# Recommendation tower: embedding lookup, pairwise feature products, three-layer top network

A Trainium2 kernel in raw Bass, and a series of changes to it. Each change is traced through the code, then its result is given.

The kernel handles 512 samples as four tiles of 128. Eleven small tables are looked up on the tensor engine by one-hot matmuls with each table split into `upper_sb` and `lower_sb`, and fifteen other tables are gathered by indirect DMA into `emb` and transposed through `turn_ps`; all features land in `embT`. `gram` forms the feature products of each sample in `gram_ps`, `take_gram` and `merge` collect them in `z_sb`, and `layer1` to `layer3` run the top network, mostly in `mlp_ps`. The list `STEPS` fixes the program order on the tensor, scalar and vector engines, and `PACE` spaces the gathers. Counting semaphores order every hand-over between engines and every reuse of a buffer or PSUM bank.

## The inputs

The reference program's inputs, by name, type and shape:

~~~text
r_bottom_output: float32 [512, 128]
ids: int32 [512, 26]
tbl_0: float32 [125000, 128]
tbl_1: float32 [1000, 128]
tbl_2: float32 [1000, 128]
tbl_3: float32 [1000, 128]
tbl_4: float32 [1250, 128]
tbl_5: float32 [1000, 128]
tbl_6: float32 [12500, 128]
tbl_7: float32 [1000, 128]
tbl_8: float32 [12500, 128]
tbl_9: float32 [1250, 128]
tbl_10: float32 [1250, 128]
tbl_11: float32 [1250, 128]
tbl_12: float32 [12500, 128]
tbl_13: float32 [12500, 128]
tbl_14: float32 [12500, 128]
tbl_15: float32 [12500, 128]
tbl_16: float32 [1000, 128]
tbl_17: float32 [1250, 128]
tbl_18: float32 [1000, 128]
tbl_19: float32 [1000, 128]
tbl_20: float32 [1000, 128]
tbl_21: float32 [12500, 128]
tbl_22: float32 [1000, 128]
tbl_23: float32 [12500, 128]
tbl_24: float32 [1250, 128]
tbl_25: float32 [1250, 128]
W_top1: float32 [479, 512]
b_top1: float32 [512]
W_top2: float32 [512, 256]
b_top2: float32 [256]
W_top3: float32 [256, 1]
~~~

## The kernel

This version passes the check below.

~~~python
import concourse.bass as bass
from concourse import mybir
from contextlib import ExitStack
P = 128
B = 512
T = B // P
D = 128
NF = 27
FP = 32
NJ = 4
Q = P // NJ
HALF = NF // 2 + 1
NBLK = 3
H1, H2 = 512, 256
C1, C2 = H1 // P, H2 // P
ONEHOT = [1, 2, 3, 5, 7, 16, 18, 19, 20, 22, 24]
GATHER = [f for f in range(26) if f not in ONEHOT]
NO = len(ONEHOT)
NG = len(GATHER)
CUT = NBLK * 4
TURN_SLOTS = [*range(1, CUT), *range(HALF, HALF + NG + 1 - CUT)]
HOT_SLOTS = [CUT, CUT + 1, NF - 2, NF - 1, *range(HALF + NG + 1 - CUT, NF - 2)]
SLOTS = [0] + [None] * (NF - 1)
for _n, _s in enumerate(TURN_SLOTS):
    SLOTS[_s] = GATHER[_n] + 1
for _n, _s in enumerate(HOT_SLOTS):
    SLOTS[_s] = ONEHOT[_n] + 1
ROWS = [*range(NF), CUT, CUT + 1, NF - 1, NF - 1, CUT + 1]
PAIR_ROWS = {0: [(CUT, 2, (0, 1)), (NF, 2, (0, 1)), (NF + 4, 1, (1,))], 1: [(NF - 2, 2, (0, 1)), (NF + 2, 2, (1, 1))]}
COPIES = {1: (0, 0), 2: (0, 1), 3: (1, 0), 4: (0, 2), 6: (1, 1)}
OP = 125
ORS = [8] * 10 + [10]
OR = max(ORS)
HALF_OF = [r // 2 for r in ORS]
BEFORE = [sum(ORS[:i]) for i in range(NO + 1)]
NPAIRS = (NO + 1) // 2
TB = 4
_cuts = [0, TB, 2 * TB, CUT - 1, NG - 1, NG]
BATCHES = list(zip(_cuts[:-1], _cuts[1:]))
NBT = len(BATCHES)
PACE = {4 + 3 * n: ("hot", n) for n in range(1, NO + 1)}
PACE.update({42: ("gram", 1), 43: ("gram", 2), 45: ("gram", 3), 47: ("gram", 4), 49: ("l1", 1), 51: ("l1", 2),
             53: ("l2", 1), 54: ("gram", 5), 56: ("l1", 3), 58: ("l1", 4)})
NBANK = 2
NTBL = 3
NPAIR = 3
WARM = 20
GH = 16
NH = Q // GH
GB = GH // 2
GW = HALF
def steps():
    hot = [("hot", i) for i in range(NO)]
    turn = [[("turn", t, n) for n in range(NBT)] for t in range(T)]
    gram = [[("gram", t, h) for h in range(NH)] for t in range(T)]
    l1 = [[("l1", t, g) for g in range(2)] for t in range(T)]
    l2 = [[("l2", t, m) for m in range(C2)] for t in range(T)]
    merge, l3 = ([(layer, t) for t in range(T)] for layer in ("merge", "l3"))
    early = turn[0] + turn[1]
    out = hot[:3]
    for n, x in enumerate(hot[3:]):
        out += early[n:n + 1] + [x]
    out += early[NO - 3:]
    out += [gram[0][0], turn[2][0], gram[0][1], merge[0], gram[1][0], turn[2][1], turn[2][2], gram[1][1], merge[1]]
    out += [l1[0][0], turn[2][3], l1[0][1], turn[2][4], ("bottom", 1), *l2[0], gram[2][0], l3[0]]
    out += [l1[1][0], turn[3][0], l1[1][1], gram[2][1], merge[2], turn[3][1], *l2[1], turn[3][2], ("bottom", 2), l3[1]]
    out += [l1[2][0], turn[3][3], l1[2][1], turn[3][4], ("bottom", 3)]
    return out + [*gram[3], merge[3], ("rest", T - 1), *l2[2], ("last", T - 1), l3[2], *l2[3], l3[3]]
STEPS = steps()
L1_ENDS = [("l1", t, 1) for t in range(T - 1)] + [("last", T - 1)]
TURNS = [x for x in STEPS if x[0] == "turn"]
TAKERS = ["act" if x[1] < 2 or x[2] != 3 else "dve" for x in TURNS]
def column(s, row):
    if row < NF:
        c = s if s < row < s + HALF else s + HALF
        return c if c != row else None
    if row < NF + 3:
        return s if ROWS[row] == NF - 1 else s + HALF
    if s == 0:
        return CUT
    return CUT + 1 if s == 1 and ROWS[row] == NF - 1 else None
def pair_place():
    places = []
    for a in range(4):
        for b in range(NBLK):
            for row in range(FP):
                c = column(4 * b + a, row)
                if c is not None:
                    i, j = sorted((SLOTS[ROWS[row]], SLOTS[c]))
                    places.append((FP * a + row, b, i * NF - i * (i + 1) // 2 + j - i - 1))
    return places
def tower(nc, bottom, ids, ids_t, tbls, hot_tbls, w1p, w1b, w2, small, out):
    fp32, fp32r, bf16, i32 = (mybir.dt.float32, mybir.dt.float32r, mybir.dt.bfloat16, mybir.dt.int32)
    ALU = mybir.AluOpType
    ACT = mybir.ActivationFunctionType
    ctx = ExitStack()
    with ctx:
        def sb(name, shape, dt=fp32):
            return ctx.enter_context(nc.sbuf_tensor(name, shape, dt))
        def ps(name, shape):
            return ctx.enter_context(nc.psum_tensor(name, shape, fp32))
        def sem(name):
            return ctx.enter_context(nc.semaphore(name))
        ident = sb("ident", [P, P])
        ids_sb = sb("ids_sb", [P, T, 26], i32)
        emb = sb("emb", [P, 2, NG, D])
        bot_sb = sb("bot_sb", [P, T, P])
        embT = sb("embT", [P, T, Q, NJ, FP])
        z_sb = sb("z_sb", [P, 2, 2, NBLK + 1, NJ, Q])
        place_i = sb("place_i", [P, NBLK + 1, NJ, Q], i32)
        far = sb("far", [P, NBLK, NJ, Q])
        row_no = sb("row_no", [P, NJ, Q])
        main_row = sb("main_row", [P, 1])
        other = sb("other", [P, NBLK, NJ, Q], i32)
        corner = sb("corner", [P, NJ, Q], i32)
        w1p_sb = sb("w1p_sb", [P, NBLK, H1])
        w1b_sb = sb("w1b_sb", [P, H1])
        w2_sb = sb("w2_sb", [P, C1, H2])
        small_sb = sb("small_sb", [P, C1 + 2 * C2])
        b1_sb = small_sb[:, 0:C1]
        b2_sb = small_sb[:, C1:C1 + C2]
        w3_sb = small_sb[:, C1 + C2:]
        h1_sb = sb("h1_sb", [P, C1, P])
        h2_sb = sb("h2_sb", [P, C2, P])
        y_sb = sb("y_sb", [P, T])
        warm_sb = sb("warm_sb", [P, B], bf16)
        row_i = sb("row_i", [P, 2, OR], i32)
        row_f = sb("row_f", [P, 2, OR])
        tbl_sb = sb("tbl_sb", [P, NTBL, OR, D])
        upper_sb = sb("upper_sb", [P, 2, OR, D], fp32r)
        lower_sb = sb("lower_sb", [P, 2, OR, D], fp32r)
        ids_bc = sb("ids_bc", [P, NTBL, 2, B], i32)
        hot = sb("hot", [P, 2, OR, B], fp32r)
        turn_ps = [ps(f"turn_ps{i}", [P, TB * P]) for i in range(NBANK)]
        gram_ps = [ps(f"gram_ps{h}", [P, 2, B]) for h in range(NH)]
        mlp_ps = ps("mlp_ps", [P, 2, B])
        pair_ps = [*gram_ps, mlp_ps]
        h1_pair = [mlp_ps[:, c // 2, c % 2 * P:(c % 2 + 1) * P] for c in range(C1)]
        h1_last = [mlp_ps[:, 0, 0:P], turn_ps[0][:, 0:P], turn_ps[1][:, 0:P], gram_ps[0][:, 0, 0:P]]
        h2_pair = [mlp_ps[:, 1, m * P:(m + 1) * P] for m in range(C2)]
        h2_last = [mlp_ps[:, m, 0:P] for m in range(C2)]
        y_ps = mlp_ps[:, 1, 3 * P:3 * P + 1]
        ids_in = sem("ids_in")
        bottom_in = sem("bottom_in")
        bottom_out = sem("bottom_out")
        w1_in, w2_in, small_in = sem("w1_in"), sem("w2_in"), sem("small_in")
        tbl_in = [sem(f"tbl_in{i}") for i in range(NTBL)]
        first_in = sem("first_in")
        idbc_in = [sem(f"idbc_in{i}") for i in range(NTBL)]
        gathered = [[sem(f"gathered{t}_{n}") for n in range(NBT)] for t in range(T)]
        const_set = sem("const_set")
        ident_zero = sem("ident_zero")
        place_set = sem("place_set")
        row_ready = sem("row_ready")
        less_ready = sem("less_ready")
        upper_ready = sem("upper_ready")
        lower_ready = sem("lower_ready")
        hot_ready = sem("hot_ready")
        warm_ready = sem("warm_ready")
        place_ready = sem("place_ready")
        other_ready = sem("other_ready")
        merged = sem("merged")
        z_rest_ready = sem("z_rest_ready")
        z0_ready = sem("z0_ready")
        turn_done = sem("turn_done")
        hot_done = sem("hot_done")
        hot_out = [sem(f"hot_out{n}") for n in range(NPAIR)]
        turn_out = {"act": sem("turn_out_act"), "dve": sem("turn_out_dve")}
        gram_done = sem("gram_done")
        gram_out = {"act": sem("gram_out_act"), "dve": sem("gram_out_dve")}
        l1_done, l2_done, l3_done = sem("l1_done"), sem("l2_done"), sem("l3_done")
        h1_ready = {"act": sem("h1_act"), "dve": sem("h1_dve")}
        h2_ready = sem("h2_ready")
        y_out = sem("y_out")
        stored = sem("stored")
        block = ctx.enter_context(nc.Block())
        def wait_copied(eng, bank, whole=True):
            n = len(range(bank, NPAIRS, NPAIR))
            eng.wait_ge(hot_out[bank], n + (whole and (NPAIRS - 1) % NPAIR == bank))
        def wait_turned(eng, u):
            e = TAKERS[u]
            eng.wait_ge(turn_out[e], sum(TAKERS[v] == e for v in range(u + 1)))
        def wait_features(eng, t):
            last = TURNS.index(("turn", t, NBT - 1))
            for e in ("act", "dve"):
                n = sum(TAKERS[v] == e for v in range(last + 1))
                if n:
                    eng.wait_ge(turn_out[e], n)
            if t == 0:
                for bank in range(NPAIR):
                    wait_copied(eng, bank, whole=False)
                eng.wait_ge(bottom_out, 1)
        def take_turn(eng, copy, x):
            u = TURNS.index(x)
            s0, s1 = BATCHES[x[2]]
            eng.wait_ge(turn_done, u + 1)
            src = turn_ps[u % NBANK][:, 0:(s1 - s0) * P].rearrange("p (s j q) -> p j q s", s=s1 - s0, j=NJ)
            first = TURN_SLOTS[s0]
            dst = embT[:, x[1], :, :, first:first + s1 - s0].rearrange("p q j s -> p j q s")
            copy(dst, src).then_inc(turn_out[TAKERS[u]], 1)
        def take_gram(eng, copy, t, h, quadrants, who):
            eng.wait_ge(gram_done, t * NH + h + 1)
            if h == 0 and t >= 2:
                eng.wait_ge(l1_done, 2 * (t - 1))
            for j in quadrants:
                for a in range(4):
                    nb = NBLK + (a < 2)
                    own = gram_ps[h][FP * j:FP * (j + 1), :, j % 2 * 2 * GW + a:]
                    own = bass.AP(own.tensor, own.offset, [own.ap[0], [GW, 2], [4, nb], [B, 2], [4 * GW, GB]])
                    dst = z_sb[FP * a:FP * (a + 1), t % 2, :, 0:nb, j, h * GH:(h + 1) * GH]
                    last = copy(dst.rearrange("p w b (k q) -> p w b k q", k=2), own)
            last.then_inc(gram_out[who], 1)
        def merge(dve, t):
            for e in ("act", "dve"):
                dve.wait_ge(gram_out[e], NH * (t + 1))
            part = z_sb[:, t % 2]
            nc.vector.copy_predicated(part[:, 0, 1:NBLK], other[:, 1:NBLK], part[:, 1, 1:NBLK])\
                .then_inc(z_rest_ready, 1)
            nc.vector.copy_predicated(part[:, 0, 0], other[:, 0], part[:, 1, 0]).then_inc(merged, 1)
            dve.wait_ge(merged, t + 1)
            nc.vector.copy_predicated(part[0:2 * FP, 0, 0], corner[0:2 * FP], part[0:2 * FP, 0, NBLK])\
                .then_inc(z0_ready, 1)
        def place_masks(dve):
            dve.wait_ge(place_set, 1)
            for a in range(4):
                quad = slice(FP * a, FP * (a + 1))
                nc.vector.tensor_scalar(far[quad], place_i[quad, 0:NBLK], float(-FP * a - a - HALF // 2), None,
                                        ALU.add).then_inc(place_ready, 1)
                nc.vector.tensor_scalar(row_no[quad], place_i[quad, 0], float(-FP * a), None, ALU.add)\
                    .then_inc(place_ready, 1)
            dve.wait_ge(place_ready, 8)
            nc.vector.tensor_tensor(far[:], far[:], far[:], ALU.mult).then_inc(place_ready, 1)
            nc.vector.tensor_scalar(main_row[:], row_no[:, 0, 0:1], NF + 1.5, None, ALU.is_lt).then_inc(place_ready, 1)
            nc.vector.tensor_scalar(corner[:], row_no[:], NF + 2.5, None, ALU.is_gt)
            dve.wait_ge(place_ready, 10)
            nc.vector.tensor_scalar(other[:], far[:], float((HALF // 2 - 1) ** 2) + 0.5, main_row[:, 0:1],
                                    ALU.is_gt, ALU.mult).then_inc(other_ready, 1)
            dve.wait_ge(other_ready, 1)
        def relu(eng, who, out, src, bias):
            if who == "act":
                return nc.scalar.activation(out, src, ACT.Relu, bias=bias)
            return nc.vector.tensor_scalar(out, src, bias, 0.0, ALU.add, ALU.max)
        def h1_place(t):
            return h1_pair if t < T - 1 else h1_last
        def h1_taker(t, c):
            return ("act", "dve")[c // 2 if t < T - 1 else c % 2]
        def layer1_out(eng, who, t):
            if t == 0:
                eng.wait_ge(small_in, 16)
            for c in range(C1):
                if h1_taker(t, c) == who:
                    eng.wait_ge(l1_done, 2 * t + (c // 2 if t < T - 1 else c) + 1)
                    relu(eng, who, h1_sb[:, c, :], h1_place(t)[c], b1_sb[:, c:c + 1]).then_inc(h1_ready[who], 1)
        def layer2_out(eng, who, t):
            place = h2_pair if t < T - 1 else h2_last
            for m in range(C2):
                if who == ("act" if t < T - 1 or m == 0 else "dve"):
                    eng.wait_ge(l2_done, t + 1 if t < T - 1 else t + m + 1)
                    relu(eng, who, h2_sb[:, m, :], place[m], b2_sb[:, m:m + 1]).then_inc(h2_ready, 1)
        @block.sync
        def _(sp):
            def load_rows(a, r0, r1, table, landed):
                sp.dma_start(tbl_sb[:, a, r0:r1, :], table[:, r0:r1, :]).then_inc(landed, 16)
            def load_table(i):
                a = i % NTBL
                if i >= NTBL:
                    sp.wait_ge(lower_ready, 2 * (i - NTBL + 1))
                sp.dma_start(ids_bc[:, a, 0, :], ids_t[i:i + 1, :].to_broadcast([P, B])).then_inc(idbc_in[a], 16)
                table = hot_tbls[:, BEFORE[i]:BEFORE[i + 1], :]
                if i == 0:
                    load_rows(a, 0, HALF_OF[0], table, first_in)
                    load_rows(a, HALF_OF[0], ORS[0], table, tbl_in[a])
                else:
                    load_rows(a, 0, ORS[i], table, tbl_in[a])
            sp.dma_start(ids_sb[:], ids.rearrange("(p t) f -> p t f", p=P)).then_inc(ids_in, 16)
            load_table(0)
            load_table(1)
            for i in range(2, 5):
                load_table(i)
            sp.dma_start(bot_sb[:], bottom.rearrange("d (t n) -> d t n", t=T)).then_inc(bottom_in, 16)
            for i in range(5, NO):
                load_table(i)
            sp.dma_start(w1p_sb[:], w1p).then_inc(w1_in, 16)
            sp.dma_start(w1b_sb[:], w1b).then_inc(w1_in, 16)
            sp.dma_start(w2_sb[:], w2.rearrange("(k p) n -> p k n", p=P)).then_inc(w2_in, 16)
            sp.dma_start(small_sb[:], small).then_inc(small_in, 16)
            sp.wait_ge(y_out, T)
            sp.dma_start(out.rearrange("(p t) o -> p (t o)", t=T), y_sb[:]).then_inc(stored, 16)
            sp.wait_ge(stored, 16)
        @block.gpsimd
        def _(pool):
            pool.memset(ident[:], 0.0).then_inc(ident_zero, 1)
            pool.iota(row_i[:, 0], pattern=[[1, OR]], base=0, channel_multiplier=ORS[0]).then_inc(const_set, 1)
            pool.iota(row_i[:, 1], pattern=[[1, OR]], base=0, channel_multiplier=OR).then_inc(const_set, 1)
            pool.iota(place_i[:], pattern=[[-4, NBLK + 1], [0, NJ], [0, Q]], base=0,
                      channel_multiplier=1).then_inc(place_set, 1)
            pool.wait_ge(ident_zero, 1)
            pool.affine_select(out=ident[:], in_=ident[:], compare_op=ALU.not_equal, fill=1.0, base=0,
                               pattern=[[-1, P]], channel_multiplier=1).then_inc(const_set, 1)
            pool.wait_ge(ids_in, 16)
            for t in range(T):
                for n, (s0, s1) in enumerate(BATCHES):
                    if t >= 2:
                        pool.wait_ge(turn_done, TURNS.index(("turn", t - 2, n)) + 1)
                    for s in range(s0, s1):
                        f = GATHER[s]
                        if t * NG + s in PACE:
                            stage, n_done = PACE[t * NG + s]
                            pool.wait_ge({"hot": hot_done, "gram": gram_done, "l1": l1_done, "l2": l2_done}[stage],
                                         n_done)
                        pool.indirect_dma_start(emb[:, t % 2, s, :], None, tbls[f],
                                                bass.IndirectOffsetOnAxis(ids_sb[:, t, f:f + 1], 0))\
                            .then_inc(gathered[t][n], 16)
        @block.scalar
        def _(act):
            def less_one(i):
                a = i % NTBL
                act.wait_ge(idbc_in[a], 16 * (i // NTBL + 1))
                if i >= NTBL:
                    act.wait_ge(hot_ready, BEFORE[i - NTBL + 1])
                nc.scalar.activation(ids_bc[0:OP, a, 1, :], ids_bc[0:OP, a, 0, :], ACT.Copy, bias=-1.0)\
                    .then_inc(less_ready, 1)
            def upper_part(i):
                b, a = i % 2, i % NTBL
                if i >= 2:
                    act.wait_ge(hot_done, i - 1)
                    act.wait_ge(lower_ready, 2 * (i - 1))
                n = HALF_OF[i]
                for r in (0, n):
                    if i == 0 and r == 0:
                        act.wait_ge(first_in, 16)
                    else:
                        act.wait_ge(tbl_in[a], 16 * (i // NTBL + 1))
                    nc.scalar.copy(upper_sb[0:OP, b, r:r + n], tbl_sb[0:OP, a, r:r + n])\
                        .then_inc(upper_ready, 1)
            def pair_out(k, part):
                act.wait_ge(hot_done, min(2 * k + 2, NO))
                pair = pair_ps[k % NPAIR]
                own = [(HOT_SLOTS[2 * k], 2, (0, 1)) if 2 * k + 1 < NO else (HOT_SLOTS[2 * k], 1, (0,))]
                rows = PAIR_ROWS.get(k, own)
                row, n, of = rows[part]
                for tiles in ([slice(0, T)] if k < NPAIRS - 1 else [slice(0, 1), slice(1, T)]):
                    nt = tiles.stop - tiles.start
                    if n == 1 or of[0] == of[1]:
                        src = pair[:, of[0]:of[0] + 1].to_broadcast([P, n, B]) if n > 1 else pair[:, of[0]:of[0] + 1]
                    else:
                        src = pair[:]
                    last = nc.scalar.copy(
                        embT[:, tiles, :, :, row:row + n].rearrange("p t q j s -> p t j q s"),
                        src[:, :, tiles.start * P:tiles.stop * P].rearrange("p s (t j q) -> p t j q s", t=nt, j=NJ))
                    if part == len(rows) - 1:
                        last.then_inc(hot_out[k % NPAIR], 1)
            less_one(0)
            upper_part(0)
            less_one(1)
            for x in STEPS:
                if x[0] == "hot" and x[1] + 1 < NO:
                    upper_part(x[1] + 1)
                if x[0] == "hot":
                    i = x[1]
                    if i + 2 < NO:
                        less_one(i + 2)
                    if i in COPIES:
                        pair_out(*COPIES[i])
                    elif i % 2 == 1 or i == NO - 1:
                        pair_out(i // 2, 0)
                    if i == 8:
                        act.wait_ge(bottom_in, 16)
                        nc.scalar.copy(embT[:, :, :, :, 0].rearrange("p t q j -> p t j q"),
                                       bot_sb[:].rearrange("p t (j q) -> p t j q", j=NJ)).then_inc(bottom_out, 1)
                elif x[0] == "turn" and TAKERS[TURNS.index(x)] == "act":
                    take_turn(act, nc.scalar.copy, x)
                elif x[0] == "gram":
                    take_gram(act, nc.scalar.copy, x[1], x[2], (2, 3), "act")
                elif x in L1_ENDS:
                    layer1_out(act, "act", x[1])
                elif x[0] == "l2" and x[2] == C2 - 1:
                    layer2_out(act, "act", x[1])
                elif x[0] == "l3":
                    t = x[1]
                    act.wait_ge(l3_done, t + 1)
                    nc.scalar.copy(y_sb[:, t:t + 1], y_ps).then_inc(y_out, 1)
        @block.vector
        def _(dve):
            nc.vector.memset(warm_sb[:], 0.0).then_inc(warm_ready, 1)
            dve.wait_ge(const_set, 2)
            nc.vector.tensor_copy(row_f[:], row_i[:]).then_inc(row_ready, 1)
            dve.wait_ge(row_ready, 1)
            for i in range(NO):
                b, a = i % 2, i % NTBL
                dve.wait_ge(idbc_in[a], 16 * (i // NTBL + 1))
                if i >= 2:
                    dve.wait_ge(hot_done, i - 1)
                rows = row_f[:, int(ORS[i] == OR)]
                single = HALF_OF[0] if i == 0 else 0
                for r in range(single):
                    nc.vector.tensor_scalar(hot[0:OP, b, r, :], ids_bc[0:OP, a, 0, :], rows[0:OP, r:r + 1],
                                            None, ALU.is_equal).then_inc(hot_ready, 1)
                dve.wait_ge(less_ready, i + 1)
                for r in range(single, ORS[i], 2):
                    nc.vector.tensor_scalar(hot[0:OP, b, r:r + 2, :], ids_bc[0:OP, a, :, :], rows[0:OP, r:r + 1],
                                            None, ALU.is_equal).then_inc(hot_ready, 2)
                dve.wait_ge(upper_ready, 2 * (i + 1))
                step = HALF_OF[i] if i < 2 else ORS[i]
                for r in range(0, ORS[i], step):
                    nc.vector.tensor_tensor(lower_sb[0:OP, b, r:r + step], tbl_sb[0:OP, a, r:r + step],
                                            upper_sb[0:OP, b, r:r + step].bitcast(fp32),
                                            ALU.subtract).then_inc(lower_ready, step // HALF_OF[i])
            place_masks(dve)
            for x in STEPS:
                if x[0] == "turn" and TAKERS[TURNS.index(x)] == "dve":
                    take_turn(dve, nc.vector.tensor_copy, x)
                elif x[0] == "gram":
                    t = x[1]
                    h = x[2]
                    take_gram(dve, nc.vector.tensor_copy, t, h, (0, 1), "dve")
                elif x[0] == "merge":
                    merge(dve, x[1])
                elif x in L1_ENDS:
                    layer1_out(dve, "dve", x[1])
                elif x[0] == "l2" and x[2] == C2 - 1:
                    layer2_out(dve, "dve", x[1])
        @block.tensor
        def _(pe):
            pe.wait_ge(warm_ready, 1)
            for _ in range(WARM):
                nc.tensor.matmul(turn_ps[0][:], warm_sb[:, 0:P], warm_sb[:], start=True, stop=True)
            def hot_table(i):
                b, bank = i % 2, pair_ps[i // 2 % NPAIR][:, i % 2]
                if i // 2 >= NPAIR:
                    pe.wait_ge(hot_out[i // 2 % NPAIR], i // 2 // NPAIR)
                n = HALF_OF[i]
                for r in range(ORS[i]):
                    if r % n == 0:
                        pe.wait_ge(upper_ready, 2 * i + r // n + 1)
                    pe.wait_ge(hot_ready, BEFORE[i] + r + 1)
                    nc.tensor.matmul(bank, upper_sb[0:OP, b, r, :], hot[0:OP, b, r, :],
                                     start=(r == 0), stop=False)
                for r in range(ORS[i]):
                    if r % n == 0:
                        pe.wait_ge(lower_ready, 2 * i + r // n + 1)
                    last = nc.tensor.matmul(bank, lower_sb[0:OP, b, r, :], hot[0:OP, b, r, :],
                                            start=False, stop=(r == ORS[i] - 1))
                last.then_inc(hot_done, 1)
            def transposes(t, n):
                s0, s1 = BATCHES[n]
                u = TURNS.index(("turn", t, n))
                if n == 0 and t == 0:
                    pe.wait_ge(const_set, 3)
                pe.wait_ge(gathered[t][n], 16 * (s1 - s0))
                if u >= NBANK:
                    wait_turned(pe, u - NBANK)
                for s in range(s0, s1):
                    last = nc.tensor.transpose(turn_ps[u % NBANK][:, (s - s0) * P:(s - s0 + 1) * P],
                                               emb[:, t % 2, s, :], ident[:])
                last.then_inc(turn_done, 1)
            def gram(t, h):
                if h == 0:
                    wait_features(pe, t)
                if t == 0 and h == 1:
                    wait_copied(pe, 1)
                if t == 1 and h == 0:
                    wait_copied(pe, (NPAIRS - 1) % NPAIR)
                if t > 0:
                    for who in ("act", "dve"):
                        pe.wait_ge(gram_out[who], (t - 1) * NH + h + 1)
                n = 1 if h == 0 or 0 < t < T - 1 else 2
                for q in range(GH):
                    for j in range(0, NJ, n):
                        own = embT[:, t, h * GH + q, j:j + n, :]
                        windows = bass.AP(own.tensor, own.offset, [own.ap[0], [FP, n], [HALF, 2], [1, GW]])
                        place = (q % GB * 2 + j % 2) * 2 * GW
                        out = gram_ps[h][FP * j:FP * (j + n), q // GB, place:place + n * 2 * GW]
                        last = nc.tensor.matmul(out, own.rearrange("p j s -> p (j s)"), windows,
                                                start=True, stop=True)
                last.then_inc(gram_done, 1)
            def bottom(t, c):
                nc.tensor.matmul(h1_place(t)[c], w1b_sb[:, c * P:(c + 1) * P], bot_sb[:, t],
                                 start=True, stop=False)
            def first_bottom(t):
                if t == 0:
                    pe.wait_ge(w1_in, 32)
                    wait_copied(pe, 2)
                else:
                    pe.wait_ge(h1_ready["act"], 2 * t)
                bottom(t, 0)
            def layer1(t, g):
                if t == 0 and g == 0:
                    first_bottom(t)
                if t > 0 and g == 1:
                    pe.wait_ge(y_out, t)
                for c in (2 * g, 2 * g + 1):
                    if c > 0:
                        bottom(t, c)
                    else:
                        pe.wait_ge(z_rest_ready, t + 1)
                        pe.wait_ge(z0_ready, t + 1)
                    for b in (*range(1, NBLK), 0):
                        last = nc.tensor.matmul(h1_place(t)[c], w1p_sb[:, b, c * P:(c + 1) * P],
                                                z_sb[:, t % 2, 0, b, :, :].rearrange("p j q -> p (j q)"),
                                                start=False, stop=(b == 0))
                last.then_inc(l1_done, 1)
            def other_bottoms(t):
                for u in range(len(TURNS) - NBANK, len(TURNS)):
                    wait_turned(pe, u)
                for c in range(1, C1):
                    if c == C1 - 1:
                        for who in ("act", "dve"):
                            pe.wait_ge(gram_out[who], t * NH + 1)
                    bottom(t, c)
            def layer1_last(t):
                pe.wait_ge(z_rest_ready, T)
                for blocks in ((1, 2), (0,)):
                    if blocks == (0,):
                        pe.wait_ge(z0_ready, T)
                    for c in range(C1):
                        for b in blocks:
                            last = nc.tensor.matmul(h1_place(t)[c], w1p_sb[:, b, c * P:(c + 1) * P],
                                                    z_sb[:, t % 2, 0, b, :, :].rearrange("p j q -> p (j q)"),
                                                    start=False, stop=(b == 0))
                        if blocks == (0,):
                            last.then_inc(l1_done, 1)
            def layer2(t, m):
                if t == 0 and m == 0:
                    pe.wait_ge(w2_in, 16)
                place = h2_pair if t < T - 1 else h2_last
                if t < T - 1 and m == 0:
                    pe.wait_ge(h1_ready["dve"], 2 * t + 2)
                if t == T - 1 and m == 1:
                    pe.wait_ge(y_out, t)
                for c in range(C1):
                    if m == 0:
                        n = c % 2 if t < T - 1 else c // 2
                        pe.wait_ge(h1_ready[h1_taker(t, c)], 2 * t + n + 1)
                    last = nc.tensor.matmul(place[m], w2_sb[:, c, m * P:(m + 1) * P], h1_sb[:, c, :],
                                            start=(c == 0), stop=(c == C1 - 1))
                if t == T - 1 or m == C2 - 1:
                    last.then_inc(l2_done, 1)
            def layer3(t):
                pe.wait_ge(h2_ready, C2 * (t + 1))
                for m in range(C2):
                    last = nc.tensor.matmul(y_ps, h2_sb[:, m, :], w3_sb[:, m:m + 1],
                                            start=(m == 0), stop=(m == C2 - 1))
                last.then_inc(l3_done, 1)
            for x in STEPS:
                if x[0] == "hot":
                    hot_table(x[1])
                elif x[0] == "turn":
                    transposes(x[1], x[2])
                elif x[0] == "gram":
                    gram(x[1], x[2])
                elif x[0] == "l1":
                    layer1(x[1], x[2])
                elif x[0] == "bottom":
                    first_bottom(x[1])
                elif x[0] == "rest":
                    other_bottoms(x[1])
                elif x[0] == "last":
                    layer1_last(x[1])
                elif x[0] == "l2":
                    layer2(x[1], x[2])
                elif x[0] == "l3":
                    layer3(x[1])
def kernel(**inputs):
    import numpy as _np
    import concourse.bacc as _bacc
    from concourse import mybir as _mybir
    from concourse.bass_utils import run_bass_kernel_spmd as _run
    nc = _bacc.Bacc("TRN2", target_bir_lowering=False, num_devices=1)
    pairs = NF * (NF - 1) // 2
    w1 = _np.asarray(inputs["W_top1"])
    ids = _np.asarray(inputs["ids"])
    w1_pairs = _np.zeros((P, NBLK, H1), w1.dtype)
    for part, block, row in pair_place():
        w1_pairs[part, block] = w1[row]
    hot_tables = _np.zeros((P, BEFORE[NO], D), _np.asarray(inputs["tbl_1"]).dtype)
    for i, f in enumerate(ONEHOT):
        hot_tables[:OP, BEFORE[i]:BEFORE[i + 1]] = _np.asarray(inputs[f"tbl_{f}"]).reshape(OP, ORS[i], D)
    laid = {
        "bottom_t": _np.asarray(inputs["r_bottom_output"]).reshape(P, T, D).transpose(2, 1, 0).reshape(D, B),
        "ids": ids,
        "ids_t": ids[:, ONEHOT].T.reshape(NO, P, T).transpose(0, 2, 1).reshape(NO, B),
        **{f"tbl_{f}": inputs[f"tbl_{f}"] for f in GATHER},
        "hot_tables": hot_tables,
        "w1_pairs": w1_pairs,
        "w1_bottom": w1[pairs:],
        "W_top2": inputs["W_top2"],
        "small": _np.concatenate([_np.asarray(inputs[n]).reshape(-1, P).T for n in ("b_top1", "b_top2", "W_top3")], 1),
    }
    arrays, aps = {}, {}
    for name, a in laid.items():
        a = _np.ascontiguousarray(a)
        arrays[f"in_{name}_dram"] = a
        aps[name] = nc.dram_tensor(f"in_{name}_dram", a.shape, _mybir.dt.from_np(a.dtype),
                                   kind="ExternalInput").ap()
    out = nc.dram_tensor("out_0_dram", (B, 1), _mybir.dt.float32, kind="ExternalOutput").ap()
    tower(nc, aps["bottom_t"], aps["ids"], aps["ids_t"], {f: aps[f"tbl_{f}"] for f in GATHER}, aps["hot_tables"],
          aps["w1_pairs"], aps["w1_bottom"], aps["W_top2"], aps["small"], out)
    r = _run(nc, [arrays], core_ids=[0])
    return r.results[0]["out_0_dram"]
~~~

## The check

Each version is built for the chip and then run in the instruction-level simulator with its race detector on. The run must end, and the outputs must be finite and agree with the reference within bounds. A version can fail by a data race (a PSUM bank conflict among them), a semaphore race, a deadlock, NaN or inf, wrong values, a read of memory that it has not written, or a refusal by the build. The simulator fills memory that was never written with NaN and refuses most reads of bytes that still belong to an earlier tile.

## Change 1, to the kernel above

~~~diff
--- before.py
+++ after.py
@@ -170,7 +170,7 @@
         gram_out = {"act": sem("gram_out_act"), "dve": sem("gram_out_dve")}
         l1_done, l2_done, l3_done = sem("l1_done"), sem("l2_done"), sem("l3_done")
         h1_ready = {"act": sem("h1_act"), "dve": sem("h1_dve")}
-        h2_ready = sem("h2_ready")
+        h2_ready = {"act": sem("h2_act"), "dve": sem("h2_dve")}
         y_out = sem("y_out")
         stored = sem("stored")
         block = ctx.enter_context(nc.Block())
@@ -256,7 +256,7 @@
             for m in range(C2):
                 if who == ("act" if t < T - 1 or m == 0 else "dve"):
                     eng.wait_ge(l2_done, t + 1 if t < T - 1 else t + m + 1)
-                    relu(eng, who, h2_sb[:, m, :], place[m], b2_sb[:, m:m + 1]).then_inc(h2_ready, 1)
+                    relu(eng, who, h2_sb[:, m, :], place[m], b2_sb[:, m:m + 1]).then_inc(h2_ready[who], 1)
         @block.sync
         def _(sp):
             def load_rows(a, r0, r1, table, landed):
@@ -464,7 +464,7 @@
                 if t > 0:
                     for who in ("act", "dve"):
                         pe.wait_ge(gram_out[who], (t - 1) * NH + h + 1)
-                n = 1 if h == 0 or 0 < t < T - 1 else 2
+                n = 1 if (t, h) == (T - 1, 0) else 2
                 for q in range(GH):
                     for j in range(0, NJ, n):
                         own = embT[:, t, h * GH + q, j:j + n, :]
@@ -537,8 +537,11 @@
                 if t == T - 1 or m == C2 - 1:
                     last.then_inc(l2_done, 1)
             def layer3(t):
-                pe.wait_ge(h2_ready, C2 * (t + 1))
                 for m in range(C2):
+                    if (t, m) == (T - 1, C2 - 1):
+                        pe.wait_ge(h2_ready["dve"], 1)
+                    else:
+                        pe.wait_ge(h2_ready["act"], C2 * t + m + 1)
                     last = nc.tensor.matmul(y_ps, h2_sb[:, m, :], w3_sb[:, m:m + 1],
                                             start=(m == 0), stop=(m == C2 - 1))
                 last.then_inc(l3_done, 1)
~~~

The change splits `h2_ready` into one semaphore per engine, lets `layer3` wait for each half of `h2_sb` separately, and pairs quadrants in every `gram` call but `(T - 1, 0)`. Two things are to be checked: whether every read of `mlp_ps` bank 1 by `layer2_out` is ordered against `layer3`'s write of `y_ps`, and whether the paired `gram` matmuls leave what `take_gram` reads in place.

At tile 0 `layer2_out` waits for `l2_done` 1 and issues two activations on the scalar engine. The first reads `mlp_ps[:, 1, 0:128]`, the second `mlp_ps[:, 1, 128:256]`, and each adds one to `h2_ready["act"]`. `y_ps` is column 384 of that bank, on all 128 partitions. `layer3(0)` starts with `pe.wait_ge(h2_ready["act"], C2 * t + m + 1)`, a wait for 1, so its first matmul may write the bank while the second activation still reads it. The Trainium skill's PSUM page forbids two engines on one bank and quadrant at once, disjoint columns included, and the hardware raises an error. At tile 3 the wait for 7 likewise leaves the vector engine's read of `h2_last[1]` uncovered, but `layer3(0)` comes earlier in `STEPS`.

A paired `gram` matmul starts at `q % GB * 56` and puts the odd quadrant's own window 28 columns further, which matches `j % 2 * 2 * GW` in `take_gram`; the cross blocks are never read. That place holds, but the write of `y_ps` is unordered.

Verdict: it fails with a data race.

Result: the version failed with a data race.

~~~text
PsumBankConflict: PSUM bank conflict (core 0): PE WRITE(mlp_ps) and the earlier Activation READ(mlp_ps) both use PSUM bank 7, partitions 0-31, and nothing orders them: the earlier instruction is Activation instruction #94 and engine PE is only synchronized with Activation instructions through #93. Two engines may not access one 2048-byte PSUM bank within the same 32-partition quadrant at the same time, reads included and whether or not their bytes overlap (here partitions 0-127 on Activation and 0-127 on PE): the bank is one single-ported RAM per partition and the hardware does not arbitrate. On trn2 the NEFF runs to completion and NRT reports TRAINIUM_NC_ERROR_TYPE_PSUM_COLLISION (NRT_EXEC_COMPLETED_WITH_ERR, code 1004), a colliding read can return corrupted data and a colliding Activation or DVE write is mostly dropped; measured for every pairing of a PE write, an Activation read or write and a DVE read or write in one block, clean across quadrants and across banks. Order the two with a semaphore wait, or put them on different banks. (neuron-cc's scheduler fences such pairs, in a pass concourse does not run; Tile serializes the accesses to each PSUM bank.)
[cut]
~~~

## Change 2, to the kernel above

~~~diff
--- before.py
+++ after.py
@@ -140,6 +140,7 @@
         h2_pair = [mlp_ps[:, 1, m * P:(m + 1) * P] for m in range(C2)]
         h2_last = [mlp_ps[:, m, 0:P] for m in range(C2)]
         y_ps = mlp_ps[:, 1, 3 * P:3 * P + 1]
+        y_last = turn_ps[0][:, P:P + 1]
         ids_in = sem("ids_in")
         bottom_in = sem("bottom_in")
         bottom_out = sem("bottom_out")
@@ -170,7 +171,7 @@
         gram_out = {"act": sem("gram_out_act"), "dve": sem("gram_out_dve")}
         l1_done, l2_done, l3_done = sem("l1_done"), sem("l2_done"), sem("l3_done")
         h1_ready = {"act": sem("h1_act"), "dve": sem("h1_dve")}
-        h2_ready = sem("h2_ready")
+        h2_ready = {"act": sem("h2_act"), "dve": sem("h2_dve")}
         y_out = sem("y_out")
         stored = sem("stored")
         block = ctx.enter_context(nc.Block())
@@ -242,6 +243,8 @@
             return nc.vector.tensor_scalar(out, src, bias, 0.0, ALU.add, ALU.max)
         def h1_place(t):
             return h1_pair if t < T - 1 else h1_last
+        def y_place(t):
+            return y_ps if t < T - 1 else y_last
         def h1_taker(t, c):
             return ("act", "dve")[c // 2 if t < T - 1 else c % 2]
         def layer1_out(eng, who, t):
@@ -256,7 +259,7 @@
             for m in range(C2):
                 if who == ("act" if t < T - 1 or m == 0 else "dve"):
                     eng.wait_ge(l2_done, t + 1 if t < T - 1 else t + m + 1)
-                    relu(eng, who, h2_sb[:, m, :], place[m], b2_sb[:, m:m + 1]).then_inc(h2_ready, 1)
+                    relu(eng, who, h2_sb[:, m, :], place[m], b2_sb[:, m:m + 1]).then_inc(h2_ready[who], 1)
         @block.sync
         def _(sp):
             def load_rows(a, r0, r1, table, landed):
@@ -379,7 +382,7 @@
                 elif x[0] == "l3":
                     t = x[1]
                     act.wait_ge(l3_done, t + 1)
-                    nc.scalar.copy(y_sb[:, t:t + 1], y_ps).then_inc(y_out, 1)
+                    nc.scalar.copy(y_sb[:, t:t + 1], y_place(t)).then_inc(y_out, 1)
         @block.vector
         def _(dve):
             nc.vector.memset(warm_sb[:], 0.0).then_inc(warm_ready, 1)
@@ -464,7 +467,7 @@
                 if t > 0:
                     for who in ("act", "dve"):
                         pe.wait_ge(gram_out[who], (t - 1) * NH + h + 1)
-                n = 1 if h == 0 or 0 < t < T - 1 else 2
+                n = 1 if (t, h) == (T - 1, 0) else 2
                 for q in range(GH):
                     for j in range(0, NJ, n):
                         own = embT[:, t, h * GH + q, j:j + n, :]
@@ -537,9 +540,12 @@
                 if t == T - 1 or m == C2 - 1:
                     last.then_inc(l2_done, 1)
             def layer3(t):
-                pe.wait_ge(h2_ready, C2 * (t + 1))
+                if t < T - 1:
+                    pe.wait_ge(h2_ready["act"], C2 * (t + 1))
                 for m in range(C2):
-                    last = nc.tensor.matmul(y_ps, h2_sb[:, m, :], w3_sb[:, m:m + 1],
+                    if t == T - 1:
+                        pe.wait_ge(h2_ready[("act", "dve")[m]], (C2 * t + 1, 1)[m])
+                    last = nc.tensor.matmul(y_place(t), h2_sb[:, m, :], w3_sb[:, m:m + 1],
                                             start=(m == 0), stop=(m == C2 - 1))
                 last.then_inc(l3_done, 1)
             for x in STEPS:
~~~

The change splits `h2_ready` by engine, gives the last tile's `layer3` output the place `y_last` in `turn_ps[0]`, and widens most `gram` matmuls to two quadrants. Two things are to be checked: whether all other use of the `turn_ps[0]` bank is over before `layer3` writes `y_last`, and whether the per-engine `h2_ready` counts cover each half of `h2_sb` that `layer3` reads.

In the last tile `turn_ps[0]` holds `h1_last[1]`, which the vector engine reads, since `h1_taker(3, 1)` is "dve". That read raises `h1_ready["dve"]` from 6 to 7. `layer2(3, 0)` waits for 7 at `c = 1`, and `layer3(3)` follows it on the tensor engine. The bank's last transposes were turn 18, and `other_bottoms` waits with `wait_turned` before writing there. So the bank is free when `y_last`, column 128, is written, and `y_place(t)` makes the copy read that column after `l3_done` 4.

The scalar engine adds two to `h2_ready["act"]` in each of tiles 0 to 2, reaching 6, and one for `m = 0` of tile 3, reaching 7. `layer3` waits for 2, 4 and 6, so both reads of `mlp_ps` bank 1 are over before `y_ps` is written. At tile 3 it waits for 7, then for `h2_ready["dve"]` 1, and its output lies outside the bank that the vector engine reads. Both halves are covered.

The paired `gram` windows still start at `q % GB * 56`, plus 28 for odd quadrants, as `take_gram` expects.

Verdict: it passes the check.

Result: the version passed the check.

## Change 3, on top of change 2

~~~diff
--- before.py
+++ after.py
@@ -382,7 +382,7 @@
                 elif x[0] == "l3":
                     t = x[1]
                     act.wait_ge(l3_done, t + 1)
-                    nc.scalar.copy(y_sb[:, t:t + 1], y_place(t)).then_inc(y_out, 1)
+                    nc.scalar.copy(y_sb[:, t:t + 1], y_ps).then_inc(y_out, 1)
         @block.vector
         def _(dve):
             nc.vector.memset(warm_sb[:], 0.0).then_inc(warm_ready, 1)
~~~

The change makes the scalar engine's copy into `y_sb` read `y_ps` for every tile, while `layer3` still writes through `y_place(t)`. Two things are to be checked: whether the bytes copied for tile `T - 1` are those its `layer3` wrote, and whether the wait on `l3_done` orders that copy after the last write of the `mlp_ps` bank it reads.

For tile 3 `layer3` writes `y_place(3)`, which is `y_last`, column 128 of `turn_ps[0]`. The copy into `y_sb[:, 3:4]` reads `y_ps`, column 384 of `mlp_ps` bank 1. The last matmul to write that column was `layer3(2)`. After it, `layer2(3, 0)` writes `mlp_ps[:, 0, 0:128]` and `layer2(3, 1)` writes `mlp_ps[:, 1, 0:128]`. Neither reaches column 384, and a matmul with `start=True` clears the bank's status bits, not the data of other columns. So the copy picks up tile 2's result, and tile 3's own result in `y_last` is never copied.

The order itself is sound. The copy waits for `l3_done` 4, which rises after `layer2(3, 1)`, the bank's last write. The vector engine's read of `h2_last[1]` is over too, because `layer3(3)` waits for `h2_ready["dve"]` 1 before its second matmul.

The bytes are therefore finite and settled, but belong to another tile. The store sends `y_sb[p, 3]` to row `p * 4 + 3`, so 128 of the 512 outputs repeat the value meant for the row before them.

Verdict: it gives wrong values.

Result: the version gave wrong values.

~~~text
output 0 (512, 1): relative error 6.285e-01 (under 2e-2 is asked for); farthest at (15, 0): 0.2505544424057007 for -0.41610443592071533
~~~

## Change 4, to the kernel above

~~~diff
--- before.py
+++ after.py
@@ -56,12 +56,12 @@
     l1 = [[("l1", t, g) for g in range(2)] for t in range(T)]
     l2 = [[("l2", t, m) for m in range(C2)] for t in range(T)]
     merge, l3 = ([(layer, t) for t in range(T)] for layer in ("merge", "l3"))
-    early = turn[0] + turn[1]
-    out = hot[:3]
-    for n, x in enumerate(hot[3:]):
+    early = turn[0] + turn[1][:4]
+    out = hot[:2]
+    for n, x in enumerate(hot[2:]):
         out += early[n:n + 1] + [x]
-    out += early[NO - 3:]
-    out += [gram[0][0], turn[2][0], gram[0][1], merge[0], gram[1][0], turn[2][1], turn[2][2], gram[1][1], merge[1]]
+    out += early[NO - 2:] + turn[1][4:]
+    out += [turn[2][0], *gram[0], merge[0], gram[1][0], turn[2][1], turn[2][2], gram[1][1], merge[1]]
     out += [l1[0][0], turn[2][3], l1[0][1], turn[2][4], ("bottom", 1), *l2[0], gram[2][0], l3[0]]
     out += [l1[1][0], turn[3][0], l1[1][1], gram[2][1], merge[2], turn[3][1], *l2[1], turn[3][2], ("bottom", 2), l3[1]]
     out += [l1[2][0], turn[3][3], l1[2][1], turn[3][4], ("bottom", 3)]
@@ -69,7 +69,8 @@
 STEPS = steps()
 L1_ENDS = [("l1", t, 1) for t in range(T - 1)] + [("last", T - 1)]
 TURNS = [x for x in STEPS if x[0] == "turn"]
-TAKERS = ["act" if x[1] < 2 or x[2] != 3 else "dve" for x in TURNS]
+HOT_END = STEPS.index(("hot", NO - 1))
+TAKERS = ["act" if STEPS.index(x) < HOT_END or x[2] != 3 else "dve" for x in TURNS]
 def column(s, row):
     if row < NF:
         c = s if s < row < s + HALF else s + HALF
@@ -122,7 +123,7 @@
         w3_sb = small_sb[:, C1 + C2:]
         h1_sb = sb("h1_sb", [P, C1, P])
         h2_sb = sb("h2_sb", [P, C2, P])
-        y_sb = sb("y_sb", [P, T])
+        y_sb = sb("y_sb", [1, B])
         warm_sb = sb("warm_sb", [P, B], bf16)
         row_i = sb("row_i", [P, 2, OR], i32)
         row_f = sb("row_f", [P, 2, OR])
@@ -139,7 +140,7 @@
         h1_last = [mlp_ps[:, 0, 0:P], turn_ps[0][:, 0:P], turn_ps[1][:, 0:P], gram_ps[0][:, 0, 0:P]]
         h2_pair = [mlp_ps[:, 1, m * P:(m + 1) * P] for m in range(C2)]
         h2_last = [mlp_ps[:, m, 0:P] for m in range(C2)]
-        y_ps = mlp_ps[:, 1, 3 * P:3 * P + 1]
+        y_ps = mlp_ps[0:1, 1, 3 * P:4 * P]
         ids_in = sem("ids_in")
         bottom_in = sem("bottom_in")
         bottom_out = sem("bottom_out")
@@ -265,7 +266,9 @@
                 a = i % NTBL
                 if i >= NTBL:
                     sp.wait_ge(lower_ready, 2 * (i - NTBL + 1))
-                sp.dma_start(ids_bc[:, a, 0, :], ids_t[i:i + 1, :].to_broadcast([P, B])).then_inc(idbc_in[a], 16)
+                n = P if i < 2 else OP
+                if i > 0:
+                    sp.dma_start(ids_bc[0:n, a, 0, :], ids_t[i:i + 1, :].to_broadcast([n, B])).then_inc(idbc_in[a], 16)
                 table = hot_tbls[:, BEFORE[i]:BEFORE[i + 1], :]
                 if i == 0:
                     load_rows(a, 0, HALF_OF[0], table, first_in)
@@ -313,6 +316,7 @@
                             .then_inc(gathered[t][n], 16)
         @block.scalar
         def _(act):
+            act.dma_start(ids_bc[:, 0, 0, :], ids_t[0:1, :].to_broadcast([P, B])).then_inc(idbc_in[0], 16)
             def less_one(i):
                 a = i % NTBL
                 act.wait_ge(idbc_in[a], 16 * (i // NTBL + 1))
@@ -379,7 +383,7 @@
                 elif x[0] == "l3":
                     t = x[1]
                     act.wait_ge(l3_done, t + 1)
-                    nc.scalar.copy(y_sb[:, t:t + 1], y_ps).then_inc(y_out, 1)
+                    nc.scalar.copy(y_sb[:].rearrange("o (p t) -> o p t", t=T)[:, :, t], y_ps).then_inc(y_out, 1)
         @block.vector
         def _(dve):
             nc.vector.memset(warm_sb[:], 0.0).then_inc(warm_ready, 1)
@@ -464,13 +468,11 @@
                 if t > 0:
                     for who in ("act", "dve"):
                         pe.wait_ge(gram_out[who], (t - 1) * NH + h + 1)
-                n = 1 if h == 0 or 0 < t < T - 1 else 2
                 for q in range(GH):
-                    for j in range(0, NJ, n):
-                        own = embT[:, t, h * GH + q, j:j + n, :]
-                        windows = bass.AP(own.tensor, own.offset, [own.ap[0], [FP, n], [HALF, 2], [1, GW]])
-                        place = (q % GB * 2 + j % 2) * 2 * GW
-                        out = gram_ps[h][FP * j:FP * (j + n), q // GB, place:place + n * 2 * GW]
+                    for j in range(0, NJ, 2):
+                        own = embT[:, t, h * GH + q, j:j + 2, :]
+                        windows = bass.AP(own.tensor, own.offset, [own.ap[0], [FP, 2], [HALF, 2], [1, GW]])
+                        out = gram_ps[h][FP * j:FP * (j + 2), q // GB, q % GB * 4 * GW:(q % GB + 1) * 4 * GW]
                         last = nc.tensor.matmul(out, own.rearrange("p j s -> p (j s)"), windows,
                                                 start=True, stop=True)
                 last.then_inc(gram_done, 1)
@@ -539,7 +541,7 @@
             def layer3(t):
                 pe.wait_ge(h2_ready, C2 * (t + 1))
                 for m in range(C2):
-                    last = nc.tensor.matmul(y_ps, h2_sb[:, m, :], w3_sb[:, m:m + 1],
+                    last = nc.tensor.matmul(y_ps, w3_sb[:, m:m + 1], h2_sb[:, m, :],
                                             start=(m == 0), stop=(m == C2 - 1))
                 last.then_inc(l3_done, 1)
             for x in STEPS:
~~~

The change turns the output into one row, `y_sb` of `[1, B]`, reorders early turns and `TAKERS`, pairs all `gram` quadrants, and moves or narrows `ids_bc` loads. Two things are to be checked: whether the unchanged store from `y_sb` to `out` is accepted and keeps element order, and whether the new `STEPS` order agrees with the `PACE` waits and `turn_out` counts.

`y_sb` is one row of 512, and the copy for tile `t` writes elements `p * 4 + t` through `[:, :, t]`. Its source, `mlp_ps[0:1, 1, 384:512]`, is `w3_sb[:, m:m + 1]` against `h2_sb[:, m, :]`, so both sides are one partition of 128 elements. The store waits for `y_out` 4. Its `[128, 4]` destination walks `out` as `p * 4 + t`, and its source walks the same 512 elements in ascending order, so counts and order agree.

Turn (0, 1) follows three tables, and its gather 7 needs `hot_done` 1. Turn (1, 3) follows ten and needs 8; turn (2, 0) follows eleven and needs 9. Gather 43 needs two grams, with four ahead of turn (2, 3); gather 58 needs four `l1` steps, with five ahead of turn (3, 3). `TAKERS` gives the vector engine turns 13 and 18 only, and every `turn_out` wait counts over that list.

Readers of `ids_bc` use rows `0:OP`, which each load fills, and `idbc_in[0]` still gains 16 per load. Paired `gram` windows keep the columns `take_gram` reads.

Verdict: it passes the check.

Result: the version passed the check.

## Change 5, on top of change 4

~~~diff
--- before.py
+++ after.py
@@ -56,12 +56,12 @@
     l1 = [[("l1", t, g) for g in range(2)] for t in range(T)]
     l2 = [[("l2", t, m) for m in range(C2)] for t in range(T)]
     merge, l3 = ([(layer, t) for t in range(T)] for layer in ("merge", "l3"))
-    early = turn[0] + turn[1][:4]
-    out = hot[:2]
-    for n, x in enumerate(hot[2:]):
+    early = turn[0] + turn[1]
+    out = hot[:3]
+    for n, x in enumerate(hot[3:]):
         out += early[n:n + 1] + [x]
-    out += early[NO - 2:] + turn[1][4:]
-    out += [turn[2][0], *gram[0], merge[0], gram[1][0], turn[2][1], turn[2][2], gram[1][1], merge[1]]
+    out += early[NO - 3:]
+    out += [gram[0][0], turn[2][0], gram[0][1], merge[0], gram[1][0], turn[2][1], turn[2][2], gram[1][1], merge[1]]
     out += [l1[0][0], turn[2][3], l1[0][1], turn[2][4], ("bottom", 1), *l2[0], gram[2][0], l3[0]]
     out += [l1[1][0], turn[3][0], l1[1][1], gram[2][1], merge[2], turn[3][1], *l2[1], turn[3][2], ("bottom", 2), l3[1]]
     out += [l1[2][0], turn[3][3], l1[2][1], turn[3][4], ("bottom", 3)]
@@ -288,7 +288,7 @@
             sp.dma_start(w2_sb[:], w2.rearrange("(k p) n -> p k n", p=P)).then_inc(w2_in, 16)
             sp.dma_start(small_sb[:], small).then_inc(small_in, 16)
             sp.wait_ge(y_out, T)
-            sp.dma_start(out.rearrange("(p t) o -> p (t o)", t=T), y_sb[:]).then_inc(stored, 16)
+            sp.dma_start(out.rearrange("b o -> o b"), y_sb[:]).then_inc(stored, 16)
             sp.wait_ge(stored, 16)
         @block.gpsimd
         def _(pool):
~~~

The change restores the kernel's earlier order of turns and grams in `steps`, keeps the `HOT_END` rule for `TAKERS`, and stores `y_sb` through a one-row view of `out`. Two things are to be checked: whether the `turn_out` waits follow the engine `TAKERS` assigns to `("turn", 1, 3)`, and whether the restored order lets every `PACE` wait and `turn_ps` reuse be satisfied.

In the restored order turn (1, 3), number 8, stands after `("hot", 10)`, so the `HOT_END` rule names the vector engine for turns 8, 13 and 18. That engine finishes its table loop and `place_masks`, then `take_turn` waits for `turn_done` 9 and raises `turn_out["dve"]` to 1. Every wait counts over the same list. Turn 10 reuses bank 0 and waits for "dve" 1. `wait_features` asks for 5 "act" at tile 0, 9 and 1 at tile 1, 13 and 2 at tile 2, 17 and 3 at tile 3. The tensor engine needs nothing from turn 8 before turn 10, so no circle forms.

Turn (0, 1) follows four tables and gather 7 needs one; turn (1, 3) follows eleven and gather 28 needs eight; turn (2, 0) needs nine. Gather 43 needs two grams with four ahead of its turn, and gather 58 needs four `l1` steps with five ahead. Each reuse of `turn_ps` waits for turn `u - NBANK`, whose copy depends on nothing later.

The store pairs the `[1, 512]` row of `y_sb` with `out` in sample order.

Verdict: it passes the check.

Result: the version passed the check.

## Change 6, on top of change 4

~~~diff
--- before.py
+++ after.py
@@ -123,7 +123,7 @@
         w3_sb = small_sb[:, C1 + C2:]
         h1_sb = sb("h1_sb", [P, C1, P])
         h2_sb = sb("h2_sb", [P, C2, P])
-        y_sb = sb("y_sb", [1, B])
+        y_sb = sb("y_sb", [P, T])
         warm_sb = sb("warm_sb", [P, B], bf16)
         row_i = sb("row_i", [P, 2, OR], i32)
         row_f = sb("row_f", [P, 2, OR])
@@ -288,7 +288,7 @@
             sp.dma_start(w2_sb[:], w2.rearrange("(k p) n -> p k n", p=P)).then_inc(w2_in, 16)
             sp.dma_start(small_sb[:], small).then_inc(small_in, 16)
             sp.wait_ge(y_out, T)
-            sp.dma_start(out.rearrange("(p t) o -> p (t o)", t=T), y_sb[:]).then_inc(stored, 16)
+            sp.dma_start(out.rearrange("b o -> o b"), y_sb[:]).then_inc(stored, 16)
             sp.wait_ge(stored, 16)
         @block.gpsimd
         def _(pool):
~~~

The change declares `y_sb` as `[P, T]` again and stores it through a one-row view of `out`, leaving `y_ps` and the scalar engine's copy as they are. Two things are to be checked: whether the rearranged `y_sb` view in that copy has the partitions and shape of `y_ps`, and whether all `B` results sit in `y_sb` in the order the store reads.

`y_sb` is declared `[P, T]`, 128 partitions of four elements. The copy still writes through `y_sb[:].rearrange("o (p t) -> o p t", t=T)[:, :, t]`. Here `o` takes the partition axis, 128, and the free axis of 4 splits into `p` of 1 and `t` of 4. Indexing by `t` leaves `[128, 1]`. The source `y_ps` is `mlp_ps[0:1, 1, 3 * P:4 * P]`, one partition of 128 elements. Both hold 128 elements, but on different axes: the output spans 128 partitions and the input spans one.

A copy cannot express that. The Trainium skill's SBUF page says an operand takes its partitions from dim 0 and that an instruction carries a single `num_active_channels` count. A copy with 128 output partitions and one input partition has no such count, so the build stops at this line in the scalar engine's block.

The store by itself is consistent, since 128 by 4 elements match the 512 of the row view and would be walked as `p * 4 + t`. It has nothing to send, because the copy that should fill `y_sb` is never built.

Verdict: the build refuses it.

Result: the version was refused by the build.

~~~text
AssertionError: tensor_copy partition size mismatch: AP[0] has 128 partitions, AP[1] has 1 partitions
  line 599, in kernel: tower(nc, aps["bottom_t"], aps["ids"], aps["ids_t"], {f: aps[f"tbl_{f}"] for f in GATHER}, aps["hot_tables"],
  line 317, in tower: @block.scalar
  line 386, in _: nc.scalar.copy(y_sb[:].rearrange("o (p t) -> o p t", t=T)[:, :, t], y_ps).then_inc(y_out, 1)
~~~

## Change 7, to the kernel above

~~~diff
--- before.py
+++ after.py
@@ -285,7 +285,7 @@
             sp.dma_start(w2_sb[:], w2.rearrange("(k p) n -> p k n", p=P)).then_inc(w2_in, 16)
             sp.dma_start(small_sb[:], small).then_inc(small_in, 16)
             sp.wait_ge(y_out, T)
-            sp.dma_start(out.rearrange("(p t) o -> p (t o)", t=T), y_sb[:]).then_inc(stored, 16)
+            sp.dma_start(out.rearrange("b o -> o b"), y_sb[:]).then_inc(stored, 16)
             sp.wait_ge(stored, 16)
         @block.gpsimd
         def _(pool):
~~~

The change stores `y_sb`, still `[P, T]`, through a view of `out` as one row of `B` elements. Two things are to be checked: whether `dma_start` accepts a `[1, B]` destination with a `[P, T]` source of the same element count, and whether walking both sides in order puts `y_sb[p, t]` at row `p * T + t` of `out`.

The source `y_sb[:]` has 128 partitions of four elements, and the destination is one row of 512, so both sides name 512 fp32 elements. Each side of a DMA has its own access pattern. The Trainium skill's DMA page chooses the engine count as the largest number up to 16 that divides both sides' slowest dimension above size one. Here that gives 16. The partitions of `y_sb` stay in dim 0, where that page requires them. The two shapes are compatible.

The source is walked by partition and then along the row, so `y_sb[p, t]` is element `p * 4 + t`. The destination view turns row `b` of `out` into element `b`, so that value lands on row `p * 4 + t`. The input side uses the same numbering: `ids.rearrange("(p t) f -> p t f", p=P)` puts sample `p * 4 + t` at partition `p` of tile `t`.

The ordering lines are untouched. `sp.wait_ge(y_out, T)` waits for all four column copies before the store, and `sp.wait_ge(stored, 16)` waits for the full completion count.

Verdict: it passes the check.

Result: the version passed the check.
